# A change to a kernel

A Trainium2 kernel in raw Bass. Each change is traced through the code before it is run; then its result is given, and at the end why.

## The inputs

The reference program's inputs, by name, type and shape:

~~~text
dense_ctx: float32 [1024, 16]
ids: int32 [1024, 32]
tbl_0: float32 [1250, 64]
tbl_1: float32 [125000, 64]
tbl_2: float32 [12500, 64]
tbl_3: float32 [12500, 64]
tbl_4: float32 [1250, 64]
tbl_5: float32 [1000, 64]
tbl_6: float32 [1000, 64]
tbl_7: float32 [125000, 64]
tbl_8: float32 [1000, 64]
tbl_9: float32 [125000, 64]
tbl_10: float32 [12500, 64]
tbl_11: float32 [1250, 64]
tbl_12: float32 [1250, 64]
tbl_13: float32 [1250, 64]
tbl_14: float32 [1000, 64]
tbl_15: float32 [12500, 64]
tbl_16: float32 [1000, 64]
tbl_17: float32 [1250, 64]
tbl_18: float32 [1250, 64]
tbl_19: float32 [1250, 64]
tbl_20: float32 [1000, 64]
tbl_21: float32 [1250, 64]
tbl_22: float32 [1000, 64]
tbl_23: float32 [1000, 64]
tbl_24: float32 [12500, 64]
tbl_25: float32 [1000, 64]
tbl_26: float32 [1250, 64]
tbl_27: float32 [12500, 64]
tbl_28: float32 [1000, 64]
tbl_29: float32 [1250, 64]
tbl_30: float32 [1000, 64]
tbl_31: float32 [1000, 64]
W_top1: float32 [272, 512]
b_top1: float32 [512]
W_top2: float32 [512, 256]
b_top2: float32 [256]
W_top3: float32 [256, 1]
L0_rec_kernel: float32 [64, 496, 64]
L0_rec_W: float32 [256, 496]
L0_rec_b: float32 [256]
~~~

## The kernel

This version passes the check below.

~~~python
import itertools
import numpy as np
import concourse.bass as bass
from concourse import mybir
from contextlib import ExitStack
F32 = mybir.dt.float32
I32 = mybir.dt.int32
ALU = mybir.AluOpType
ACT = mybir.ActivationFunctionType
FIELDS, DIM, BATCH, DENSE = 32, 64, 1024, 16
P = 128
BLOCKS = FIELDS // 2
C_OUT, H1, H2 = 256, 512, 256
PASS_ROWS = (128, 384, 384, 128)
NPASS = len(PASS_ROWS)
EARLY = 2
PASS_AT = [sum(PASS_ROWS[:p]) for p in range(NPASS)]
XT_AT = (384, 0, 384, 0)
XT_AFTER = (None, None, 0, 1)
XT_ROWS = 768
HALF = 512
HALVES = BATCH // HALF
def steps_of_a_pass():
    steps = []
    def extra(kind, w):
        a = 8 * w
        e = a + 4
        even, odd = {
            "X": ((a + 2, (a, a + 1)), (e + 3, (e, e + 1))),
            "Y": ((e, (e + 2, e + 1)), (a + 1, (a, a + 3))),
            "Z": ((e + 2, (e + 1, e + 3)), (a + 3, (a, a + 2))),
        }[kind]
        return (kind, w, 4 * w + 3, even, odd)
    for n in range(1, BLOCKS):
        for m in range(n - n % 2):
            steps.append(("R", m, n, (2 * n, (2 * m, 2 * m + 1)), (2 * n + 1, (2 * m, 2 * m + 1))))
        if n % 8 == 7:
            steps += [extra("X", n // 4 - 1), extra("X", n // 4)]
        if n % 4 == 0:
            steps += [extra("Y", n // 4 - 1), extra("Z", n // 4 - 1)]
    return steps + [extra("Y", 3), extra("Z", 3)]
STEPS = steps_of_a_pass()
NSTEPS = len(STEPS)
assert NSTEPS == FIELDS * (FIELDS - 1) // 8
MACROS = [(p, s, HALF // PASS_ROWS[p]) for p in range(NPASS) for s in range(0, NSTEPS, HALF // PASS_ROWS[p])]
NM = len(MACROS)
TBUFS = 3
PRODS = 7
COLS = 32
def product_cols(p):
    return COLS if PASS_ROWS[p] > P else P
QUARTERS = 4
PART_STEPS = 64
LAG = TBUFS
def group_size(p):
    return 1 if product_cols(p) == COLS else 4
def part_of(i):
    p, s, _ = MACROS[i]
    return p, s // PART_STEPS
def groups():
    out = []
    for _, members in itertools.groupby(range(NM), part_of):
        members = list(members)
        n = -(-len(members) // group_size(MACROS[members[0]][0]))
        cuts = [len(members) * k // n for k in range(n + 1)]
        out += [members[a:b] for a, b in zip(cuts, cuts[1:])]
    return out
GROUPS = groups()
GROUP_OF = {i: g for g, members in enumerate(GROUPS) for i in members}
PART_END = [g for g, members in enumerate(GROUPS)
            if g + 1 == len(GROUPS) or part_of(members[0]) != part_of(GROUPS[g + 1][0])]
SUMS_BEHIND = {members[-1] + LAG: g for g, members in enumerate(GROUPS) if members[-1] + LAG < NM}
SUMS_LEFT = [g for g, members in enumerate(GROUPS) if members[-1] + LAG >= NM]
assert part_of(GROUPS[SUMS_LEFT[0]][0]) == part_of(NM - 1)
assert max(map(len, GROUPS)) + LAG <= PRODS
def pij_row(s, h, half):
    return P * (2 * (s // PART_STEPS) + half) + COLS * (2 * (s % 2) + h) + s // 2 % COLS
FREE_ROW, FREE_ROWS = 30, DENSE // 4
assert pij_row(NSTEPS - 1, 0, 1) % 32 == FREE_ROW - 1 and 2 * (32 - FREE_ROW) == FREE_ROWS
NB = NPASS * BLOCKS
GSLOTS = 8
TILES = max(PASS_ROWS) // P
def tiles_in(b):
    return PASS_ROWS[b // BLOCKS] // P
def landed(b):
    return sum(32 * tiles_in(i) for i in range(b % GSLOTS, b + 1, GSLOTS))
def needs(i):
    p, s, k = MACROS[i]
    return p * BLOCKS + max(STEPS[s + j][2] for j in range(k))
TURNED = 2 * BLOCKS
EVENTS = [("w", 0), ("x", (0,)), ("w", 1), ("x", (1,)), ("x", (2,)), ("x", (3,)), ("x", (4,)), ("w", 2), ("x", (5,)),
          ("w", 3), ("x", (6,)), ("x", (7,))]
EVENTS += [("x", (b, b + 1)) for b in range(8, BLOCKS, 2)] + [("x", (b,)) for b in range(BLOCKS, TURNED)]
EVENT_OF = {b: e for e, (kind, bs) in enumerate(EVENTS) if kind == "x" for b in bs}
FOLDED = max(e for e, (kind, _) in enumerate(EVENTS) if kind != "x") + 1
def last_macro(p):
    return max(i for i in range(NM) if MACROS[i][0] == p)
YSLOTS = 4
def slot_count(b, each):
    return each * sum(1 for i in range(TURNED, b + 1) if i % YSLOTS == b % YSLOTS)
def event_places():
    lead, each = 5.5, 1.25
    lands, at = [], lead
    for b in range(NB):
        at += 2 * tiles_in(b) * each
        lands.append(at)
    before, pre, post, e, now = {}, {}, {}, 0, 8.0
    def due(e):
        return lands[EVENTS[e][1][-1]] if EVENTS[e][0] == "x" else 0
    turns, turn = {}, TURNED
    for i in range(NM):
        p, _, k = MACROS[i]
        share = k * PASS_ROWS[p] / HALF
        ahead = needs(min(i + (6 if k > 1 else 11), NM - 1))
        while turn < NB and (turn <= ahead or (lands[turn] + 1 <= now and len(turns.get(i, ())) < 1)):
            turns.setdefault(i, []).append(turn)
            now = max(now, lands[turn])
            turn += 1
        while e < len(EVENTS) and e <= EVENT_OF.get(needs(i), -1):
            before.setdefault(i, []).append(e)
            now = max(now, due(e)) + 1.5
            e += 1
        now += 0.86 * share
        if i in SUMS_BEHIND:
            if e < len(EVENTS) and due(e) <= now:
                pre.setdefault(i, []).append(e)
                now += 0.6
                e += 1
            now += 0.43 * share * len(GROUPS[SUMS_BEHIND[i]]) + (0.28 if product_cols(p) > COLS else 0)
            if e < len(EVENTS) and due(e) <= now:
                post.setdefault(i, []).append(e)
                now += 0.6
                e += 1
    assert e == len(EVENTS) and turn == NB
    return before, pre, post, turns
EVENTS_BEFORE, EVENTS_PRE, EVENTS_POST, TURNS_BEFORE = event_places()
USERS = [(kind, n) for i in range(NM) for kind, n in (
    [("event", e) for e in EVENTS_BEFORE.get(i, ())] + [("macro", i)]
    + [("event", e) for e in EVENTS_PRE.get(i, []) + EVENTS_POST.get(i, [])])]
USE_OF = {user: n for n, user in enumerate(USERS)}
assert USERS[-TBUFS:] == [("macro", i) for i in range(NM - TBUFS, NM)]
PLACE = {EVENTS[e][1][-1]: i for i, es in EVENTS_BEFORE.items() for e in es if EVENTS[e][0] == "x"}
PLACE |= {EVENTS[e][1][-1]: i + 1 for at in (EVENTS_PRE, EVENTS_POST) for i, es in at.items() for e in es}
PLACE |= {b: i + (5 if MACROS[i][2] > 1 else 10) for i, bs in TURNS_BEFORE.items() for b in bs}
TURN_OF = {b: n for n, b in enumerate(range(TURNED, NB))}
MIX_USES = []
for p in range(NPASS):
    for w in range(4):
        uses = [i for i, (q, s, k) in enumerate(MACROS) if q == p
                and any(STEPS[s + j][0] in "YZ" and STEPS[s + j][1] == w for j in range(k))]
        MIX_USES.append((p, w, uses[0], uses[-1]))
MIX_AT = {}
for n, (p, w, first, _) in enumerate(MIX_USES):
    at = max(first - (6 if p else 1), PLACE[p * BLOCKS + 4 * w + 3], MIX_USES[n - 2][3] + 1 if n > 1 else 0)
    assert at <= first
    MIX_AT.setdefault(at, []).append(n)
K_CHUNKS = [(0, 4), (4, 8)] + [(s, min(s + 12, NSTEPS)) for s in range(8, NSTEPS, 12)]
K_CHUNK_OF = {s: c for c, (a, b) in enumerate(K_CHUNKS) for s in range(a, b)}
K_HELD = {c: c - 2 for c in range(2, 2 + GSLOTS)}
WARM_UPS = {0: 6}
FOLD_BIAS_AT = 40
TOWER_LOADS = 3
def build(nc, dense_t, ids, tables, w_pair, b_pair, w1, w1t, b1, w2, b2, w3, kres_in, ident_in, sel_in, squares, out):
    ctx = ExitStack()
    with ctx:
        def sb(name, shape, dt=F32):
            return ctx.enter_context(nc.sbuf_tensor(name, shape, dt))
        def sem(name):
            return ctx.enter_context(nc.semaphore(name))
        xt = sb("xt", [P, BLOCKS, XT_ROWS])
        kres = sb("kres", [P, NSTEPS * P])
        prod = sb("prod", [P, PRODS, 2, 512])
        gathered = [sb(f"gathered{i}", [P, TILES, P]) for i in range(GSLOTS)]
        turned = sb("turned", [P, YSLOTS, TILES, P])
        mixed = sb("mixed", [P, 2, 2, 2, max(PASS_ROWS)])
        pij = sb("pij", [P, QUARTERS, BATCH])
        w_eff = sb("w_eff", [P, QUARTERS, H1])
        w2_sb = sb("w2_sb", [P, 4, H2])
        w3_sb = sb("w3_sb", [P, 2])
        b2_sb = sb("b2_sb", [P, H2 // P])
        b_eff = sb("b_eff", [P, H1 // P])
        b1_sb = sb("b1_sb", [P, H1 // P])
        w1t_sb = sb("w1t_sb", [P, H1 // P, C_OUT])
        bp_sb = sb("bp_sb", [P, C_OUT])
        b_fold = sb("b_fold", [P, H1 // P])
        ident = sb("ident", [P, P])
        sel = sb("sel", [P, 2 * COLS - 1])
        idx = sb("idx", [P, BATCH // P, FIELDS], I32)
        wp_sb = pij[:, 0:2, HALF:]
        w1_sb = pij[:, 2:4, HALF:]
        h1 = kres[:, 0:4 * BATCH].rearrange("p (c n) -> p c n", c=4)
        h2 = kres[:, 4 * BATCH:6 * BATCH].rearrange("p (c n) -> p c n", c=2)
        y_sb = kres[0:1, 6 * BATCH:7 * BATCH]
        t_ps = ctx.enter_context(nc.psum_tensor("t_ps", [P, TBUFS, 2, 512], F32))
        acc = ctx.enter_context(nc.psum_tensor("acc", [P, 2, 512], F32))
        banks = [t_ps[:, (len(USERS) + i // 2) % TBUFS, i % 2, :] for i in range(2 * TBUFS)]
        def buffer(kind, n):
            return t_ps[:, USE_OF[kind, n] % TBUFS]
        idx_in = sem("idx_in")
        ident_loaded = sem("ident_loaded")
        sel_in_sb = sem("sel_in_sb")
        idx_rest_in = sem("idx_rest_in")
        w_in = sem("w_in")
        bias_in = sem("bias_in")
        bias_steps = sem("bias_steps")
        k_in = [sem(f"k_in{c}") for c in range(len(K_CHUNKS))]
        block_in = [sem(f"block_in{i}") for i in range(GSLOTS)]
        turned_ready = sem("turned_ready")
        out_moved = [sem(f"out_moved{i}") for i in range(YSLOTS)]
        moved = [sem(f"moved{i}") for i in range(YSLOTS)]
        tp_filled = sem("tp_filled")
        tp_stored = sem("tp_stored")
        mixed_ready = sem("mixed_ready")
        t_ready = sem("t_ready")
        prod_ready = sem("prod_ready")
        summed = sem("summed")
        pij_ready = sem("pij_ready")
        w_eff_in = sem("w_eff_in")
        dense_in = [sem(f"dense_in{p}") for p in range(NPASS)]
        tower_in = sem("tower_in")
        mm_done = sem("mm_done")
        act_done = sem("act_done")
        out_done = sem("out_done")
        block = ctx.enter_context(nc.Block())
        @block.sync
        def _(sp):
            def load_k(c):
                a, b = K_CHUNKS[c]
                sp.dma_start(kres[:, a * P:b * P], kres_in[:, a * P:b * P]).then_inc(k_in[c], 16)
            def free_rows(x, g, cols):
                return x[32 * g + FREE_ROW:32 * g + 32, QUARTERS - 2:, cols]
            ids_at = ids.rearrange("(t p) f -> p t f", p=P)
            sp.dma_start(idx[:, 0, :], ids_at[:, 0, :]).then_inc(idx_in, 16)
            sp.dma_start(ident[:], ident_in).then_inc(ident_loaded, 16)
            load_k(0)
            load_k(1)
            sp.dma_start(idx[:, 1:, :], ids_at[:, 1:, :]).then_inc(idx_rest_in, 16)
            sp.dma_start(sel[:], sel_in).then_inc(sel_in_sb, 16)
            for c in range(2, len(K_CHUNKS)):
                if c in K_HELD:
                    sp.wait_ge(block_in[K_HELD[c]], landed(K_HELD[c]))
                load_k(c)
            for dst, src in ((w1t_sb[:], w1t.rearrange("p (m c) -> p m c", c=C_OUT)), (bp_sb[:], b_pair), (b1_sb[:], b1)):
                sp.dma_start(dst, src).then_inc(bias_in, 16)
            for dst, src in ((w2_sb[:], w2.rearrange("(c p) n -> p c n", p=P)), (w3_sb[:], w3), (b2_sb[:], b2)):
                sp.dma_start(dst, src).then_inc(tower_in, 16)
            sp.wait_ge(tp_stored, FOLDED)
            for g in range(4):
                row = C_OUT + FREE_ROWS * g
                sp.dma_start(free_rows(w_eff, g, slice(0, H1)),
                             w1[row:row + FREE_ROWS, :].rearrange("(q r) n -> r q n", q=2)).then_inc(w_eff_in, 16)
            def move_out(b):
                k = tiles_in(b)
                sp.wait_ge(turned_ready, TURN_OF[b] + 1)
                if b - YSLOTS >= TURNED:
                    sp.wait_ge(moved[b % YSLOTS], slot_count(b - YSLOTS, 16))
                for q in range(4):
                    sp.dma_start(squares[b % YSLOTS, :, :, 0:k, q, :].rearrange("k r t c -> r t k c"),
                                 turned[32 * q:32 * q + 32, b % YSLOTS, 0:k, :].rearrange("r t (k c) -> r t k c", k=4),
                                 ).then_inc(out_moved[b % YSLOTS], 16)
            def move_in(b):
                p, n = b // BLOCKS, b % BLOCKS
                if XT_AFTER[p] is not None and n == 0:
                    sp.wait_ge(prod_ready, last_macro(XT_AFTER[p]) + 1)
                sp.wait_ge(out_moved[b % YSLOTS], slot_count(b, 64))
                sp.dma_start(xt[:, n, XT_AT[p]:XT_AT[p] + PASS_ROWS[p]],
                             squares[b % YSLOTS, :, :, 0:tiles_in(b), :, :].rearrange("k r t q c -> (k r) (t q c)"),
                             ).then_inc(moved[b % YSLOTS], 16)
            def load_dense(p):
                sp.wait_ge(pij_ready, QUARTERS * (p + 1))
                rows = slice(PASS_AT[p], PASS_AT[p] + PASS_ROWS[p])
                for g in range(4):
                    sp.dma_start(free_rows(pij, g, rows),
                                 dense_t[FREE_ROWS * g:FREE_ROWS * (g + 1), rows].rearrange("(q r) n -> r q n", q=2),
                                 ).then_inc(dense_in[p], 16)
            for b in range(TURNED, NB):
                move_out(b)
                if b > TURNED:
                    move_in(b - 1)
                if (b - 1) % BLOCKS == BLOCKS - 1:
                    load_dense((b - 1) // BLOCKS - 1)
            move_in(NB - 1)
            for p in range(EARLY, NPASS):
                load_dense(p)
            sp.wait_ge(act_done, HALVES * (4 + 2 + 1))
            sp.dma_start(out, y_sb).then_inc(out_done, 16)
            sp.wait_ge(out_done, 16)
        @block.gpsimd
        def _(pool):
            pool.wait_ge(idx_in, 16)
            for b in range(NB):
                p, n = b // BLOCKS, b % BLOCKS
                if (p, n) == (1, 0):
                    pool.wait_ge(idx_rest_in, 16)
                if GSLOTS <= b < GSLOTS + TURNED:
                    pool.wait_ge(tp_filled, EVENT_OF[b - GSLOTS] + 1)
                elif b >= GSLOTS + TURNED:
                    pool.wait_ge(turned_ready, TURN_OF[b - GSLOTS] + 1)
                for t in range(tiles_in(b)):
                    for half in range(2):
                        f = 2 * n + half
                        pool.indirect_dma_start(
                            out=gathered[b % GSLOTS][:, t, DIM * half:DIM * (half + 1)], out_offset=None,
                            in_=tables[f],
                            in_offset=bass.IndirectOffsetOnAxis(ap=idx[:, PASS_AT[p] // P + t, f:f + 1], axis=0),
                        ).then_inc(block_in[b % GSLOTS], 16)
        @block.tensor
        def _(pe):
            def wait_for_buffer(kind, n):
                use = USE_OF[kind, n]
                if use >= TBUFS:
                    kind, n = USERS[use - TBUFS]
                    pe.wait_ge(prod_ready if kind == "macro" else tp_stored, n + 1)
            def event(e):
                kind, what = EVENTS[e]
                for _ in range(WARM_UPS.get(e, 0)):
                    pe.matmul(acc[:, 0, 0:P], ident[:], ident[:], start=True, stop=True)
                wait_for_buffer("event", e)
                to = buffer("event", e)
                if kind == "x":
                    for n, b in enumerate(what):
                        pe.wait_ge(block_in[b % GSLOTS], landed(b))
                        for t in range(tiles_in(b)):
                            mm = pe.transpose(to[:, n, P * t:P * (t + 1)], gathered[b % GSLOTS][:, t, :], ident[:])
                else:
                    if what == 0:
                        pe.wait_ge(w_in, 32)
                    for c in range(2):
                        mm = pe.matmul(to[:, 0, :], wp_sb[:, c, P * what:P * (what + 1)], w1_sb[:, c, :],
                                       start=(c == 0), stop=(c == 1))
                mm.then_inc(tp_filled, 1)
            seen = {"k": -1, "x": -1}
            def products(i):
                p, first, k = MACROS[i]
                rows, cols = PASS_ROWS[p], product_cols(p)
                while seen["k"] < K_CHUNK_OF[first + k - 1]:
                    seen["k"] += 1
                    pe.wait_ge(k_in[seen["k"]], 16)
                while seen["x"] < needs(i):
                    seen["x"] += 1
                    b = seen["x"]
                    if b >= TURNED:
                        pe.wait_ge(moved[b % YSLOTS], slot_count(b, 16))
                    elif b == min(needs(i), TURNED - 1):
                        pe.wait_ge(tp_stored, EVENT_OF[b] + 1)
                wait_for_buffer("macro", i)
                to = buffer("macro", i)
                for s in range(k):
                    for c in range(0, P, cols):
                        for h in range(2):
                            centre = STEPS[first + s][3 + h][0]
                            at = (first + s) * P + c
                            mm = pe.matmul(to[c:c + cols, h, s * rows:(s + 1) * rows],
                                           kres[64 * h:64 * h + 64, at:at + cols],
                                           xt[64 * h:64 * h + 64, centre // 2, XT_AT[p]:XT_AT[p] + rows],
                                           start=True, stop=True)
                mm.then_inc(t_ready, 1)
            def sum_over_e(g):
                p, part = part_of(GROUPS[g][0])
                rows = PASS_ROWS[p]
                if g and part_of(GROUPS[g - 1][0]) != (p, part):
                    pe.wait_ge(pij_ready, p * QUARTERS + 2 * part)
                pe.wait_ge(prod_ready, GROUPS[g][-1] + 1)
                for i in GROUPS[g]:
                    _, first, k = MACROS[i]
                    for s in range(k):
                        c = (first + s) // 2 % COLS
                        for h in range(2):
                            col = COLS * (2 * ((first + s) % 2) + h)
                            for half in range(2):
                                side = slice(64 * half, 64 * half + 64)
                                mm = pe.matmul(acc[col:col + COLS, half, 0:rows], sel[side, COLS - 1 - c:2 * COLS - 1 - c],
                                               prod[side, i % PRODS, h, s * rows:(s + 1) * rows],
                                               start=(c == 0), stop=(c == COLS - 1 or first + s >= NSTEPS - 2))
                mm.then_inc(summed, 1)
            pe.wait_ge(ident_loaded, 16)
            for i in range(NM):
                for e in EVENTS_BEFORE.get(i, ()):
                    event(e)
                products(i)
                for e in EVENTS_PRE.get(i, ()):
                    event(e)
                if i in SUMS_BEHIND:
                    if SUMS_BEHIND[i] == 0:
                        pe.wait_ge(sel_in_sb, 16)
                    sum_over_e(SUMS_BEHIND[i])
                for e in EVENTS_POST.get(i, ()):
                    event(e)
            count = [0]
            def layer_bank(terms):
                n = count[0]
                count[0] += 1
                if n >= len(banks):
                    pe.wait_ge(act_done, n - len(banks) + 1)
                for k, (w, x) in enumerate(terms):
                    mm = pe.matmul(banks[n % len(banks)], w, x, start=(k == 0), stop=(k == len(terms) - 1))
                mm.then_inc(mm_done, 1)
            def first_layer(half, m):
                layer_bank([(w_eff[:, c, P * m:P * (m + 1)], pij[:, c, half * HALF:(half + 1) * HALF])
                            for c in range(QUARTERS)])
            pe.wait_ge(tower_in, 16 * TOWER_LOADS)
            pe.wait_ge(w_eff_in, 16 * 4)
            for p in range(EARLY):
                pe.wait_ge(dense_in[p], 16 * 4)
            pe.wait_ge(prod_ready, NM - 2)
            first_layer(0, 0)
            first_layer(0, 1)
            for g in SUMS_LEFT:
                sum_over_e(g)
            for m in range(2, 4):
                first_layer(0, m)
            for p in range(EARLY, NPASS):
                pe.wait_ge(dense_in[p], 16 * 4)
            for m in range(4):
                first_layer(1, m)
            for half in range(HALVES):
                pe.wait_ge(act_done, 4 * half + 4)
                for m in range(2):
                    layer_bank([(w2_sb[:, c, P * m:P * (m + 1)], h1[:, c, half * HALF:(half + 1) * HALF])
                                for c in range(4)])
            for c in range(2):
                pe.wait_ge(act_done, HALVES * (4 + 2) - 1 + c)
                for half in range(HALVES):
                    mm = pe.matmul(banks[half][32 * half:32 * half + 1, :], w3_sb[:, c:c + 1],
                                   h2[:, c, half * HALF:(half + 1) * HALF], start=(c == 0), stop=(c == 1))
            mm.then_inc(mm_done, 1)
        @block.vector
        def _(dve):
            def factors(i, s, k):
                p, first, _ = MACROS[i]
                kind, m, _, _, _ = STEPS[first + s]
                rows = slice(XT_AT[p], XT_AT[p] + PASS_ROWS[p])
                if kind == "R":
                    return xt[:, m:m + k, rows].unsqueeze(1).to_broadcast([P, 2, k, PASS_ROWS[p]])
                if kind == "X":
                    return xt[:, 4 * m:4 * (m + k), rows].rearrange("p (s h o) n -> p h s o n", s=k, h=2)[:, :, :, 0, :]
                at = "YZ".index(kind)
                return mixed[:, (4 * p + m) % 2, :, at:at + k, 0:PASS_ROWS[p]]
            def multiply(i):
                p, first, k = MACROS[i]
                for n, use in enumerate(MIX_USES):
                    if use[2] == i:
                        dve.wait_ge(mixed_ready, n + 1)
                dve.wait_ge(t_ready, i + 1)
                if i >= PRODS:
                    dve.wait_ge(summed, GROUP_OF[i - PRODS] + 1)
                to, t = (x[:, :, 0:k * PASS_ROWS[p]].rearrange("p h (s n) -> p h s n", s=k)
                         for x in (prod[:, i % PRODS, :, :], buffer("macro", i)))
                row = [STEPS[first + s][:3] for s in range(k)]
                whole = all(r == ("R", row[0][1] + s, row[0][2]) for s, r in enumerate(row))
                at = k if whole else min(k, 2)
                for s in range(0, k, at):
                    last = nc.vector.tensor_tensor(to[:, :, s:s + at, :], t[:, :, s:s + at, :], factors(i, s, at),
                                                   ALU.mult)
                last.then_inc(prod_ready, 1)
            def fold_bias():
                dve.wait_ge(bias_in, 48)
                nc.vector.tensor_tensor(w1t_sb[:], w1t_sb[:], bp_sb[:].unsqueeze(1).to_broadcast([P, H1 // P, C_OUT]),
                                        ALU.mult).then_inc(bias_steps, 1)
                dve.wait_ge(bias_steps, 1)
                nc.vector.tensor_reduce(b_fold[:], w1t_sb[:], mybir.AxisListType.X, ALU.add).then_inc(bias_steps, 1)
                dve.wait_ge(bias_steps, 2)
                nc.vector.tensor_tensor(b_eff[:], b_fold[:], b1_sb[:], ALU.add).then_inc(bias_steps, 1)
            def turn(b):
                dve.wait_ge(block_in[b % GSLOTS], landed(b))
                if b - YSLOTS >= TURNED:
                    dve.wait_ge(out_moved[b % YSLOTS], slot_count(b - YSLOTS, 64))
                k = tiles_in(b)
                nc.vector.transpose(turned[:, b % YSLOTS, 0:k, :].rearrange("p t n -> p (t n)"),
                                    gathered[b % GSLOTS][:, 0:k, :].rearrange("p t n -> p (t n)"),
                                    ).then_inc(turned_ready, 1)
            for i in range(NM):
                for b in TURNS_BEFORE.get(i, ()):
                    turn(b)
                if i == FOLD_BIAS_AT:
                    fold_bias()
                multiply(i)
        @block.scalar
        def _(act):
            act.dma_start(wp_sb, w_pair.rearrange("(c p) n -> p c n", p=P)).then_inc(w_in, 16)
            act.dma_start(w1_sb, w1[0:C_OUT, :].rearrange("(c p) n -> p c n", p=P)).then_inc(w_in, 16)
            def copy(dst, src):
                return nc.scalar.activation(dst, src, ACT.Copy)
            def store(e):
                kind, what = EVENTS[e]
                act.wait_ge(tp_filled, e + 1)
                if kind == "x":
                    p, n, k = what[0] // BLOCKS, what[0] % BLOCKS, len(what)
                    last = copy(xt[:, n:n + k, XT_AT[p]:XT_AT[p] + PASS_ROWS[p]],
                                buffer("event", e)[:, 0:k, 0:PASS_ROWS[p]])
                else:
                    last = copy(w_eff[:, what, :], buffer("event", e)[:, 0, :])
                last.then_inc(tp_stored, 1)
            def mix(n):
                p, w, _, _ = MIX_USES[n]
                if n > 1:
                    act.wait_ge(prod_ready, MIX_USES[n - 2][3] + 1)
                for b in range(p * BLOCKS + 4 * w, p * BLOCKS + 4 * w + 4):
                    if b >= TURNED:
                        act.wait_ge(moved[b % YSLOTS], slot_count(b, 16))
                if b < TURNED:
                    act.wait_ge(tp_stored, EVENT_OF[b] + 1)
                rows = slice(XT_AT[p], XT_AT[p] + PASS_ROWS[p])
                a, c, e, g = (xt[:, 4 * w + i, rows] for i in range(4))
                to = mixed[:, n % 2, :, :, 0:PASS_ROWS[p]]
                lo, hi = slice(0, DIM), slice(DIM, P)
                copy(to[lo, 0, 0], g[lo])
                copy(to[hi, 0, 0], e[hi])
                copy(to[lo, 0, 1], e[hi])
                copy(to[hi, 0, 1], g[hi])
                copy(to[lo, 1], a[lo].unsqueeze(1).to_broadcast([DIM, 2, PASS_ROWS[p]]))
                copy(to[hi, 1, 0], c[hi])
                copy(to[hi, 1, 1], c[lo]).then_inc(mixed_ready, 1)
            def store_pij(g):
                p, part = part_of(GROUPS[g][0])
                act.wait_ge(summed, g + 1)
                copy(pij[:, 2 * part:2 * part + 2, PASS_AT[p]:PASS_AT[p] + PASS_ROWS[p]], acc[:, :, 0:PASS_ROWS[p]],
                     ).then_inc(pij_ready, 2)
            for i in range(NM):
                for e in EVENTS_BEFORE.get(i, ()):
                    store(e)
                for m in MIX_AT.get(i, ()):
                    mix(m)
                for e in EVENTS_PRE.get(i, ()):
                    store(e)
                if i in SUMS_BEHIND and SUMS_BEHIND[i] in PART_END:
                    store_pij(SUMS_BEHIND[i])
                for e in EVENTS_POST.get(i, ()):
                    store(e)
            count = [0]
            def finish(dst, bias):
                n = count[0]
                count[0] += 1
                act.wait_ge(mm_done, n + 1)
                nc.scalar.activation(dst, banks[n % len(banks)], ACT.Relu, bias=bias).then_inc(act_done, 1)
            act.wait_ge(bias_steps, 3)
            act.wait_ge(tower_in, 16 * TOWER_LOADS)
            for half in range(HALVES):
                for m in range(4):
                    if (half, m) == (0, 2):
                        store_pij(len(GROUPS) - 1)
                    finish(h1[:, m, half * HALF:(half + 1) * HALF], b_eff[:, m:m + 1])
            for half in range(HALVES):
                for m in range(2):
                    finish(h2[:, m, half * HALF:(half + 1) * HALF], b2_sb[:, m:m + 1])
            act.wait_ge(mm_done, HALVES * (4 + 2) + 1)
            for half in range(HALVES):
                copy(y_sb[:, half * HALF:(half + 1) * HALF],
                     banks[half][32 * half:32 * half + 1, :]).then_inc(act_done, 1)
def lay_out(inputs):
    a = {k: np.asarray(v) for k, v in inputs.items()}
    rows, cols = np.triu_indices(FIELDS, k=1)
    number = {(int(i), int(j)): p for p, (i, j) in enumerate(zip(rows, cols))}
    k_in, w_in = a["L0_rec_kernel"], a["L0_rec_W"]
    kres = np.zeros((2, DIM, NSTEPS, 2, DIM), k_in.dtype)
    w_pair = np.zeros((C_OUT, QUARTERS * P), w_in.dtype)
    for s, step in enumerate(STEPS):
        for h in range(2):
            centre, leaves = step[3 + h]
            for half, leaf in enumerate(leaves):
                n = number[min(leaf, centre), max(leaf, centre)]
                k_pair = k_in[:, n, :]
                kres[h, :, s, half, :] = k_pair if leaf < centre else k_pair.T
                w_pair[:, pij_row(s, h, half)] = w_in[:, n]
    sel = np.zeros((P, 2 * COLS - 1), np.float32)
    sel[:, COLS - 1] = 1.0
    def columns(x):
        return np.ascontiguousarray(x.reshape(-1, P).T)
    return {
        "dense_t": np.ascontiguousarray(a["dense_ctx"].T), "ids": a["ids"],
        **{f"tbl_{f}": a[f"tbl_{f}"] for f in range(FIELDS)},
        "w_pair": w_pair, "b_pair": np.broadcast_to(a["L0_rec_b"].reshape(1, -1), (P, C_OUT)),
        "w1": a["W_top1"],
        "w1t": a["W_top1"][:C_OUT].T.reshape(H1 // P, P, C_OUT).transpose(1, 0, 2).reshape(P, -1), "b1": columns(a["b_top1"]), "w2": a["W_top2"], "b2": columns(a["b_top2"]),
        "w3": columns(a["W_top3"]), "kres": kres.reshape(P, NSTEPS * P),
        "ident": np.eye(P, dtype=np.float32), "sel": sel,
    }
def kernel(**inputs):
    import concourse.bacc as bacc
    from concourse.bass_utils import run_bass_kernel_spmd
    arrays = {f"{k}_dram": np.ascontiguousarray(v) for k, v in lay_out(inputs).items()}
    nc = bacc.Bacc("TRN2", target_bir_lowering=False, num_devices=1)
    d = {k[:-5]: nc.dram_tensor(k, v.shape, mybir.dt.from_np(v.dtype), kind="ExternalInput").ap()
         for k, v in arrays.items()}
    out = nc.dram_tensor("y_dram", (1, BATCH), F32, kind="ExternalOutput").ap()
    squares = nc.dram_tensor("squares_dram", (YSLOTS, 4, 32, TILES, 4, 32), F32, kind="Internal").ap()
    build(nc, d["dense_t"], d["ids"], [d[f"tbl_{f}"] for f in range(FIELDS)], d["w_pair"], d["b_pair"], d["w1"],
          d["w1t"], d["b1"], d["w2"], d["b2"], d["w3"], d["kres"], d["ident"], d["sel"], squares, out)
    r = run_bass_kernel_spmd(nc, [arrays], core_ids=[0])
    return np.asarray(r.results[0]["y_dram"]).reshape(BATCH, 1)
~~~

## The check

Each version is built for the chip and then run in the instruction-level simulator with its race detector on. The run must end, and the outputs must be finite and agree with the reference within bounds. A version can fail by a data race, a semaphore race, a deadlock, NaN or inf, wrong values, a read of memory that it has not written, or a refusal by the build. The simulator fills memory that was never written with NaN and refuses most reads of bytes that still belong to an earlier tile.

## Change 1, to the kernel above

~~~diff
--- before.py
+++ after.py
@@ -111,7 +111,7 @@
     for i in range(NM):
         p, _, k = MACROS[i]
         share = k * PASS_ROWS[p] / HALF
-        ahead = needs(min(i + (6 if k > 1 else 11), NM - 1))
+        ahead = needs(min(i + (6 if k > 1 else 5), NM - 1))
         while turn < NB and (turn <= ahead or (lands[turn] + 1 <= now and len(turns.get(i, ())) < 1)):
             turns.setdefault(i, []).append(turn)
             now = max(now, lands[turn])
~~~

### Trace

1. The diff has one hunk. In `event_places`, `ahead` for macros with k = 1 (passes 1 and 2, 384 rows) becomes `needs(i + 5)` where it was `needs(i + 11)`. It touches `TURNS_BEFORE` (position of `turn(b)` on the vector queue, b = 32..63), `PLACE`, and through it `MIX_AT`. No shape, bank or semaphore increment changes.

2. Numbering. Pass 0 has macros 0..30, pass 1 31..154, pass 2 155..278, pass 3 279..309. Inside a pass, block n is first needed at step: n=2 at 0, 3 at 2, 4 at 4 (Y0, Z0 at 8, 9), 5 at 10, 6 at 14, 7 at 20 (X at 26, 27), 8 at 28, 9 at 38, 10 at 46. In pass 2 macro i = 155 + step.

3. When is a turn placed? Either forced (`turn <= ahead`), now 5 macros before first need, or by `lands[turn] + 1 <= now`, one per macro. So the model clock must be run.
 - `lands`: pass 0 ends at 45.5; block 16+n lands at 45.5 + 7.5(n+1); block 32+n at 165.5 + 7.5(n+1). So 37: 210.5, 38: 218, 39: 225.5, 40: 233, 41: 240.5.
 - Pass 1: block 18 lands at 68 and is placed behind macro 29, so `now` is about 70.6 at step 0. Block 19 gives 77 at step 2, block 20 gives 84.5 at step 4, 21 gives 92 at step 10, 22 gives 99.5 at step 14, 23 gives 107 at step 20.
 - Afterwards each macro costs 0.645 + 0.3225 = 0.9675, and blocks 24..31 are landed in time and cost 0.6 each. Pass 2 begins at 107 + 104·0.9675 + 8·0.6 ≈ 212.4. Pass 2 has no events, so `now` = 212.4 + 0.9675·step.

4. Does the build's `assert at <= first` trip? Block 35 is placed by landing (196.5) in pass 1, so `PLACE` is well before macro 163. Block 39, placed at 170, gives 180 ≤ 191. Block 51 is needed at 279; a forced placement at 274 would give 284 > 281, but it lands at 295.5, near step 87 of pass 2 (macro 242), so `PLACE` is about 252. Block 63 lands at 325.5, giving about 283 ≤ 309. The asserts hold.

5. Positions in pass 2. Block 38: 219 is reached at step 7. Block 39: 226.5 needs step 14.55, so step 15; forced also at step 15, since needs(169 + 5) is step 19, block 38, and needs(175) is block 39. Block 40: 234 is reached at step 23, and the force is also at 23. Block 41: 241.5 is reached at step 31.

6. Is a turn 5 macros ahead of its own use enough? The sync queue decides: `move_out(b)` comes first, then `if b > TURNED: move_in(b - 1)`. So `move_in(38)` is issued only after `move_out(39)`, which does `sp.wait_ge(turned_ready, TURN_OF[b] + 1)`, that is `turned_ready` ≥ 8, turn 39. Hence block b reaches `xt` only after turn b+1 has run, and turn b+1 must sit at or before the first macro that needs b.

7. Test by hand:
 - Block 38 is first needed at step 14 (macro 169). Turn 39 sits before `multiply(170)`, after `multiply(169)`.
 - Tensor queue at `products(169)`: `pe.wait_ge(moved[b % YSLOTS], slot_count(b, 16))` is `moved[2]` ≥ 32 (blocks 34 and 38).
 - Sync queue: stands in `move_out(39)` before `move_in(38)`.
 - Vector queue: stands in `multiply(169)` on `dve.wait_ge(t_ready, i + 1)`, 170, which only `products(169)` supplies.
 The three wait in a ring. Nothing else increments `turned_ready`.

8. The margin at block 39 is about 0.5 of model time (225.97 against 226.5). Is the finding an artefact of rounding? The next pairs settle it: block 39 is needed at step 20 and turn 40 sits at 23; block 40 is needed at step 28 and turn 41 at 31. Those miss by about 2 units of model time, far beyond any slip in the sums. With the old 11, turn 39 was forced at step 9, turn 40 at 17, turn 41 at 27, each before the limit of 14, 20, 28; the old value covered a gap of 10 between blocks.

9. Other places: `mix` on the scalar queue waits on `moved` too, so it cannot free the ring. No new access to memory appears, and ordering by `block_in`, `out_moved` and `summed` is unchanged, so no race is added.

10. Weighing: the fault is certain on every schedule, since all queues involved are in program order. Forecast: the build's own asserts pass, then the run stops for ever in pass 2 near macro 169, with tensor, vector and sync engines waiting on each other.

Verdict before the run: it deadlocks (chance of passing: 4 in 100).

### Result

The version deadlocked.

~~~text
DeadlockException: Deadlock detected!
simulate(): machine quiescent with 5 timeline(s) still parked — deadlock:
  Core 0: DVE waits for PE, PE waits for SP, SP waits for DVE.
  Core 0: DVE is stuck at I-7066 (EventSemaphore, just before kernel.py:453): t_ready (Sem139) is 169 and must be >= 170. PE I-4094 (Matmult, kernel.py:353) would add 1, but comes 8 instructions after I-4086, where PE is stuck; 140 more instructions would add to it.
  Core 0: PE is stuck at I-4086 (EventSemaphore, just before kernel.py:353): moved2 (Sem134) is 16 and must be >= 32. SP I-150 (DMACopy, kernel.py:266) would add 16, but comes 5 instructions after I-144, where SP is stuck; 6 more instructions would add to it.
  Core 0: SP is stuck at I-144 (EventSemaphore, just before kernel.py:258): turned_ready (Sem127) is 7 and must be >= 8. DVE I-7070 (StreamTranspose, kernel.py:469) would add 1, but comes 3 instructions after I-7066, where DVE is stuck; 24 more instructions would add to it.
  Core 0: PL is stuck at I-1063 (RegisterMove, just before kernel.py:302): turned_ready (Sem127) is 7 and must be >= 8. DVE I-7070 (StreamTranspose, kernel.py:469) would add 1, but comes 3 instructions after I-7066, where DVE is stuck; 24 more instructions would add to it.
  Core 0: ACT is stuck at I-7742 (EventSemaphore, just before kernel.py:483): moved2 (Sem134) is 16 and must be >= 32. SP I-150 (DMACopy, kernel.py:266) would add 16, but comes 5 instructions after I-144, where SP is stuck; 6 more instructions would add to it.
~~~

## Trying a fix

Steps 6 and 7 found it: `t_ready` stuck at 169, `moved2` at 16 of 32 and `turned_ready` at 7 of 8 are macro 169, block 38 and turn 39. Issuing `move_in(b)` right after `move_out(b)` removes the dependence on turn b+1 and keeps the new 5.

~~~diff
--- before.py
+++ after.py
@@ -276,9 +276,7 @@
             for b in range(TURNED, NB):
                 move_out(b)
-                if b > TURNED:
-                    move_in(b - 1)
+                move_in(b)
                 if (b - 1) % BLOCKS == BLOCKS - 1:
                     load_dense((b - 1) // BLOCKS - 1)
-            move_in(NB - 1)
             for p in range(EARLY, NPASS):
                 load_dense(p)
~~~

Turns 39, 40 and 41 at steps 15, 23 and 31 precede the first needs of blocks 39, 40 and 41 at 20, 28 and 38. `move_in(32)` and `move_in(48)` come earlier but keep their `prod_ready` waits, before `load_dense`. The waits on `out_moved` and `moved` still guard both sides of each slot, and all counts stay. A hidden ordering once supplied by the later turn is the small remaining risk. Chance of passing: 93 in 100.

The patched version passed the check.

The run confirms that the ring is gone and that no hidden fault shows; the patched version was not run on a chip. The patch cures the fault: `move_in(b)` no longer stands behind turn b+1, and the 5 stays. It gives up an overlap, in pass 3 too, since SP now stands on `out_moved` of block b before it can issue `move_out(b + 1)`. No other place needs mending.

## Why change 1 failed

The rule is in the code: every queue runs in order, so a wait for turn b+1 that stands in front of `move_in(b)` makes that turn a condition for the first use of block b. In the passing kernel these lines were protected by the 11, which forced turn 39 at step 9, before block 38 was needed at step 14.

A chip would hang too; the Trainium skill's page on debugging hangs lists unsatisfiable semaphore waits as a cause (not run).

The trace in hindsight. Steps 6 and 7 decided it: the one-behind `move_in`, then the waits at macro 169, as the message has them.

Step 8 is false in one number: "turn 41 at 27". With 11, forced turns lift `now` to 225.5 at step 9, from where it runs on to 233.24 at step 17 (turn 40, landed at 233, adds no lift), so at step 26 `now` is about 241.95, past 241.5, and turn 41 is placed there by landing. It is still before step 28.

The doubt about the 0.5 margin at block 39 is settled: `turned_ready` stood at 7 when macro 169 was reached. Step 9 also holds on the ring, since ACT is parked on `moved2`. The patched version leaves the placement as the change made it, and its pass shows that turns 39, 40 and 41 come early enough once each block depends on its own turn alone.

To carry over. When a placement distance is shortened on one in-order queue, check whether another queue handles item b only after a wait for item b+1; the turn of b+1 must then precede the first use of b, not only its own.
